# Moving the step-size clamp and the dt·x product from the load phase into the scan phase, one batch at a time

A Trainium2 kernel in raw Bass, reviewed for correctness before it was run.

## The reference

~~~python
import numpy as np
import jax
import jax.numpy as jnp
def _softmax(x, axis=-1):
    return jax.nn.softmax(x, axis=axis)
def _gelu(x):
    return jax.nn.gelu(x, approximate=True)
def _silu(x):
    return jax.nn.silu(x)
def _sigmoid(x):
    return jax.nn.sigmoid(x)
def _layernorm(x, axis=-1, eps=1e-05):
    m = jnp.mean(x, axis=axis, keepdims=True)
    v = jnp.var(x, axis=axis, keepdims=True)
    return (x - m) / jnp.sqrt(v + eps)
def _scatter_add(tgt, idx, src, axis=0):
    return tgt.at[idx].add(src)
def _segment_sum(src, seg, n):
    return jax.ops.segment_sum(src, seg, n)
kernel_name = 'mk_seq_preln_d1_jaxref_r4_2655cb'
def setup_inputs(seed: int=0):
    np.random.seed(seed)
    _w = jnp.asarray
    def _L0_attn_setup():
        import jax, jax.numpy as jnp
        import numpy as np
        B_, L_, D_, N_ = (16, 256, 256, 8)
        def soft_clamp(x, mn, mx, sharp):
            c = (mx + mn) / 2.0
            r = (mx - mn) / 2.0
            xn = (x - c) / (r + 1e-08)
            return jnp.tanh(xn * sharp) / sharp * r + c
        def _forward(x, W_dt, b_dt, W_B, W_C, A_log, D_param):
            Bb, L, D = x.shape
            N = W_B.shape[0]
            dt = soft_clamp(jax.nn.softplus(jnp.einsum('bld,ed->ble', x, W_dt) + b_dt), 0.001, 0.1, 0.5)
            Bp = jnp.einsum('bld,nd->bln', x, W_B)
            Cp = jnp.einsum('bld,nd->bln', x, W_C)
            A = -jnp.exp(soft_clamp(A_log, -5.0, 5.0, 0.5))
            def step(h, inp):
                t, x_t, dt_t, B_t, C_t = inp
                dA = jnp.exp(soft_clamp(dt_t[:, :, None] * A[None], -8.0, 8.0, 0.5))
                h = h * dA + (dt_t * x_t)[:, :, None] * B_t[:, None, :]
                hnorm = jnp.sqrt(jnp.sum(h.astype(jnp.float32) ** 2, axis=(1, 2), keepdims=True))
                scale = jnp.minimum(20.0 / (hnorm + 1e-08), 1.0).astype(h.dtype)
                h = jnp.where(t % 10 == 0, h * scale, h)
                y = jnp.einsum('bdn,bn->bd', h, C_t) + D_param * x_t
                return (h, y)
            h0 = jnp.zeros((Bb, D, N), dtype=x.dtype)
            ts = jnp.arange(L)
            xs = (ts, jnp.swapaxes(x, 0, 1), jnp.swapaxes(dt, 0, 1), jnp.swapaxes(Bp, 0, 1), jnp.swapaxes(Cp, 0, 1))
            _, ys = jax.lax.scan(step, h0, xs)
            return jnp.swapaxes(ys, 0, 1)
        key = jax.random.key(seed)
        ks = jax.random.split(key, 6)
        x = jax.random.normal(ks[0], (B_, L_, D_), dtype=jnp.float32)
        W_dt = jax.random.normal(ks[1], (D_, D_), dtype=jnp.float32) * 0.02
        b_dt = jnp.full((D_,), -2.0, dtype=jnp.float32)
        W_B = jax.random.normal(ks[2], (N_, D_), dtype=jnp.float32) * (1.0 / np.sqrt(D_))
        W_C = jax.random.normal(ks[3], (N_, D_), dtype=jnp.float32) * (1.0 / np.sqrt(D_))
        A_log = jax.random.normal(ks[4], (D_, N_), dtype=jnp.float32) * 0.1
        D_param = jnp.full((D_,), 0.1, dtype=jnp.float32)
        return {'x': x, 'W_dt': W_dt, 'b_dt': b_dt, 'W_B': W_B, 'W_C': W_C, 'A_log': A_log, 'D_param': D_param}
    _L0_attn_in = _L0_attn_setup()
    def _L0_ffn_setup():
        import jax, jax.numpy as jnp
        import numpy as np
        S, B, D = (256, 2, 256)
        E, TOPK = (15, 3)
        F = 256
        FS = 512
        def _uinit(k, shape, out_dim):
            std = out_dim ** (-0.5)
            return jax.random.uniform(k, shape, jnp.float32, -std, std)
        key = jax.random.key(seed)
        ks = jax.random.split(key, 10)
        return {'x': jax.random.normal(ks[0], (S, B, D), jnp.float32), 'gate_w': jax.random.normal(ks[1], (E, D), jnp.float32) * D ** (-0.5), 'fc1_w': _uinit(ks[2], (E, 2 * F, D), 2 * F), 'fc1_b': _uinit(ks[3], (E, 2 * F), 2 * F), 'geglu_mult': jnp.ones((E, F), jnp.float32), 'fc2_w': _uinit(ks[4], (E, D, F), D), 'fc2_b': _uinit(ks[5], (E, D), D), 's_fc1_w': _uinit(ks[6], (2 * FS, D), 2 * FS), 's_fc1_b': _uinit(ks[7], (2 * FS,), 2 * FS), 's_geglu_mult': jnp.ones((FS,), jnp.float32), 's_fc2_w': _uinit(ks[8], (D, FS), D), 's_fc2_b': _uinit(ks[9], (D,), D)}
    _L0_ffn_in = _L0_ffn_setup()
    _d = {'L0_attn_x': _L0_attn_in['x'], 'L0_attn_W_dt': _L0_attn_in['W_dt'], 'L0_attn_b_dt': _L0_attn_in['b_dt'], 'L0_attn_W_B': _L0_attn_in['W_B'], 'L0_attn_W_C': _L0_attn_in['W_C'], 'L0_attn_A_log': _L0_attn_in['A_log'], 'L0_attn_D_param': _L0_attn_in['D_param'], 'L0_ffn_gate_w': _L0_ffn_in['gate_w'], 'L0_ffn_fc1_w': _L0_ffn_in['fc1_w'], 'L0_ffn_fc1_b': _L0_ffn_in['fc1_b'], 'L0_ffn_geglu_mult': _L0_ffn_in['geglu_mult'], 'L0_ffn_fc2_w': _L0_ffn_in['fc2_w'], 'L0_ffn_fc2_b': _L0_ffn_in['fc2_b'], 'L0_ffn_s_fc1_w': _L0_ffn_in['s_fc1_w'], 'L0_ffn_s_fc1_b': _L0_ffn_in['s_fc1_b'], 'L0_ffn_s_geglu_mult': _L0_ffn_in['s_geglu_mult'], 'L0_ffn_s_fc2_w': _L0_ffn_in['s_fc2_w'], 'L0_ffn_s_fc2_b': _L0_ffn_in['s_fc2_b']}
    _x0 = _d['L0_attn_x']
    _d['L0_attn_x'] = jax.random.normal(jax.random.fold_in(jax.random.key(seed), 1), (8, 1024, 256), dtype=_x0.dtype)
    del _x0
    return _d
def reference(L0_attn_x, L0_attn_W_dt, L0_attn_b_dt, L0_attn_W_B, L0_attn_W_C, L0_attn_A_log, L0_attn_D_param, L0_ffn_gate_w, L0_ffn_fc1_w, L0_ffn_fc1_b, L0_ffn_geglu_mult, L0_ffn_fc2_w, L0_ffn_fc2_b, L0_ffn_s_fc1_w, L0_ffn_s_fc1_b, L0_ffn_s_geglu_mult, L0_ffn_s_fc2_w, L0_ffn_s_fc2_b):
    def _L0_attn_ref(x, W_dt, b_dt, W_B, W_C, A_log, D_param):
        import jax, jax.numpy as jnp
        import numpy as np
        B_, L_, D_, N_ = (16, 256, 256, 8)
        def soft_clamp(x, mn, mx, sharp):
            c = (mx + mn) / 2.0
            r = (mx - mn) / 2.0
            xn = (x - c) / (r + 1e-08)
            return jnp.tanh(xn * sharp) / sharp * r + c
        def _forward(x, W_dt, b_dt, W_B, W_C, A_log, D_param):
            Bb, L, D = x.shape
            N = W_B.shape[0]
            dt = soft_clamp(jax.nn.softplus(jnp.einsum('bld,ed->ble', x, W_dt) + b_dt), 0.001, 0.1, 0.5)
            Bp = jnp.einsum('bld,nd->bln', x, W_B)
            Cp = jnp.einsum('bld,nd->bln', x, W_C)
            A = -jnp.exp(soft_clamp(A_log, -5.0, 5.0, 0.5))
            def step(h, inp):
                t, x_t, dt_t, B_t, C_t = inp
                dA = jnp.exp(soft_clamp(dt_t[:, :, None] * A[None], -8.0, 8.0, 0.5))
                h = h * dA + (dt_t * x_t)[:, :, None] * B_t[:, None, :]
                hnorm = jnp.sqrt(jnp.sum(h.astype(jnp.float32) ** 2, axis=(1, 2), keepdims=True))
                scale = jnp.minimum(20.0 / (hnorm + 1e-08), 1.0).astype(h.dtype)
                h = jnp.where(t % 10 == 0, h * scale, h)
                y = jnp.einsum('bdn,bn->bd', h, C_t) + D_param * x_t
                return (h, y)
            h0 = jnp.zeros((Bb, D, N), dtype=x.dtype)
            ts = jnp.arange(L)
            xs = (ts, jnp.swapaxes(x, 0, 1), jnp.swapaxes(dt, 0, 1), jnp.swapaxes(Bp, 0, 1), jnp.swapaxes(Cp, 0, 1))
            _, ys = jax.lax.scan(step, h0, xs)
            return jnp.swapaxes(ys, 0, 1)
        return _forward(x, W_dt, b_dt, W_B, W_C, A_log, D_param)
    def _L0_ffn_ref(x, gate_w, fc1_w, fc1_b, geglu_mult, fc2_w, fc2_b, s_fc1_w, s_fc1_b, s_geglu_mult, s_fc2_w, s_fc2_b):
        import jax, jax.numpy as jnp
        import numpy as np
        S, B, D = (256, 2, 256)
        E, TOPK = (15, 3)
        F = 256
        FS = 512
        def _uinit(k, shape, out_dim):
            std = out_dim ** (-0.5)
            return jax.random.uniform(k, shape, jnp.float32, -std, std)
        s, b, d = x.shape
        xt = x.reshape(-1, d)
        T = xt.shape[0]
        logits = xt @ gate_w.T
        scores = jax.nn.softmax(logits, axis=-1)
        topk_w, topk_idx = jax.lax.top_k(scores, TOPK)
        topk_w = topk_w / (jnp.sum(topk_w, axis=-1, keepdims=True) + 1e-20)
        comb = jnp.zeros((T, E), xt.dtype).at[jnp.arange(T)[:, None], topk_idx].add(topk_w)
        h = jnp.einsum('td,efd->etf', xt, fc1_w) + fc1_b[:, None, :]
        xh, g = (h[..., :F], h[..., F:])
        a = jax.nn.gelu(g, approximate=False) * xh * geglu_mult[:, None, :]
        yexp = jnp.einsum('etf,edf->etd', a, fc2_w) + fc2_b[:, None, :]
        y = jnp.einsum('etd,te->td', yexp, comb)
        hs = xt @ s_fc1_w.T + s_fc1_b
        xs, gs = (hs[..., :FS], hs[..., FS:])
        as_ = jax.nn.gelu(gs, approximate=False) * xs * s_geglu_mult
        ys = as_ @ s_fc2_w.T + s_fc2_b
        return (y + ys).reshape(s, b, d)
    x = L0_attn_x
    x = x + _L0_attn_ref(_layernorm(x, axis=-1), L0_attn_W_dt, L0_attn_b_dt, L0_attn_W_B, L0_attn_W_C, L0_attn_A_log, L0_attn_D_param)
    x = x + _L0_ffn_ref(_layernorm(x, axis=-1), L0_ffn_gate_w, L0_ffn_fc1_w, L0_ffn_fc1_b, L0_ffn_geglu_mult, L0_ffn_fc2_w, L0_ffn_fc2_b, L0_ffn_s_fc1_w, L0_ffn_s_fc1_b, L0_ffn_s_geglu_mult, L0_ffn_s_fc2_w, L0_ffn_s_fc2_b)
    return x
_drawn_inputs = setup_inputs
def setup_inputs(seed=0):
    import zlib
    import numpy as np
    out = dict(_drawn_inputs(seed))
    spreads = {'L0_attn_b_dt': (-2.0, 0.2),
     'L0_attn_D_param': (0.10000000149011612, 0.6),
     'L0_ffn_geglu_mult': (1.0, 0.6),
     'L0_ffn_s_geglu_mult': (1.0, 0.6)}
    factors = {'L0_ffn_fc1_b': 8.0, 'L0_ffn_fc2_b': 3.311, 'L0_ffn_s_fc1_b': 8.0}
    for name, (base, spread) in spreads.items():
        noise = np.random.default_rng([zlib.crc32(name.encode()), seed]).standard_normal(out[name].shape)
        drawn = base * np.exp(spread * noise) if base else spread * noise
        out[name] = jnp.asarray(drawn.astype(out[name].dtype))
    for name, factor in factors.items():
        out[name] = (out[name] * factor).astype(out[name].dtype)
    return out
~~~

## The kernel before

This version passed the check below.

Parts that the change does not touch are left out, as marked.

~~~python
from contextlib import ExitStack
import concourse.bass as bass
from concourse import mybir
F32 = mybir.dt.float32
I32 = mybir.dt.int32
U32 = mybir.dt.uint32
BF16 = mybir.dt.bfloat16
ALU = mybir.AluOpType
ACT = mybir.ActivationFunctionType
AX = mybir.AxisListType
ds = bass.ds
P = 128
EPS = 1e-5
DT_MID, DT_HALF = (0.1 + 0.001) / 2.0, (0.1 - 0.001) / 2.0
SHARP = 0.5
A_HALF = 5.0
DA_HALF = 8.0
NORM_MAX = 20.0
NORM2_SURE = 399.9
SEG = 10
TOPK = 3
SLOTS = 4
SLOTS_LOG = 2
class Memory:
    pass
def model_kernel(nc, x, W_dt_t, b_dt, W_bc_t, A_log, D_param, gate_t, fc1_t, fc1_b, mult_t, fc2_t,
                 fc2_b, s_fc1_t, s_fc1_b, s_mult, s_fc2_t, s_fc2_b, out):
    NB, T, D = x.shape
    N = A_log.shape[1]
    E, F = mult_t.shape[1], mult_t.shape[0]
    FS = s_mult.shape[0]
    TOK = NB * T
    TILES = TOK // P
    KD = D // P
    XT = TOK * TOPK // P + E
    XT += -XT % 8
    R = KD * N
    NSEG = T // SEG
    TAIL = T - NSEG * SEG
    NORMS = -(-T // SEG)
    Q = 32
    GT = 4
    GROUPS = TILES // GT
# ... lines 44 to 47 left out
    x_skip = nc.dram_tensor("x_skip", (TOK, D), F32, kind="Internal").ap()
    x_mid = nc.dram_tensor("x_mid", (TOK, D), F32, kind="Internal").ap()
    x_norm = nc.dram_tensor("x_norm", (TOK, D), F32, kind="Internal").ap()
    row_choice = nc.dram_tensor("row_choice", (XT * P, 1), F32, kind="Internal").ap()
    choice_out = nc.dram_tensor("choice_out", (TOK * SLOTS + XT * P, D), F32, kind="Internal").ap()
    with ExitStack() as ctx:
        def sb(name, shape, dt=F32):
            return ctx.enter_context(nc.sbuf_tensor(name, shape, dt))
        phase_sems = []
        phase_no = [0]
        def sem(name):
            phase_sems.append(nc.alloc_semaphore(f"{name}_of{phase_no[0]}"))
            return phase_sems[-1]
        passed = ctx.enter_context(nc.semaphore("passed"))
        def settle(eng):
            eng.sem_inc(passed, 1)
        def wait(eng, signal, count):
            if not isinstance(count, int) or count > 0:
                eng.wait_ge(signal, count)
        def rounds(eng, n, body):
            body(0)
            with eng.Fori(1, n) as i:
                body(i)
        def steps(eng, n, body, unroll):
            rounds = n // unroll
            for c in range(unroll):
# ... lines 74 to 77 left out
            for c in range(unroll):
                body(rounds - 1, c, (rounds - 1) * unroll + c)
        def pairwise(eng, n, body):
            for j in range(2):
                body(j, j)
# ... lines 83 to 94 left out
        bank = ctx.enter_context(nc.psum_tensor("bank", [P, 8, 512], F32))
# ... lines 96 to 108 left out
        KS = FS // P
        GN = GT * P
        G1 = 10
        def shared_expert(phase_sb, weights, g0, n, to, summed_up=None):
# ... lines 113 to 197 left out
            def gelus(act, j, s):
                for i in range(KS):
                    c = j * KS + i
                    act.wait_ge(gate_done, c + 1)
                    wait(act, glu_made, c - 1)
                    settle(act)
                    act.activation(sgel[i % 2][:], bank[:, 2 * (i % 2), :], ACT.Gelu,
                                   bias=sb1[:, KS + i:KS + i + 1]).then_inc(gelu_made, 1)
            def glu_part(dve, j, s, i):
                c = j * KS + i
                dve.wait_ge(x_done, c + 1)
                dve.wait_ge(gelu_made, c + 1)
                wait(dve, o_done, 2 * (j - 1))
                settle(dve)
                dve.scalar_tensor_tensor(sglu[s][:, i, :], bank[:, 2 * (i % 2) + 1, :], sb1[:, i:i + 1],
                                         sgel[i % 2][:], ALU.add, ALU.mult).then_inc(glu_made, 1)
            def glus(dve, j, s):
                for i in range(KS):
# ... lines 216 to 227 left out
            (sh.load_xa, sh.move, sh.move_last, sh.products, sh.copy_xT, sh.gelus, sh.glu_part, sh.glus, sh.add_out) = (
                load_xa, move, move_last, products, copy_xT, gelus, glu_part, glus, add_out)
            return sh
        with ExitStack() as part:
            def sb(name, shape, dt=F32):
                return part.enter_context(nc.sbuf_tensor(name, shape, dt))
            a_neg = sb("a_neg", [P, KD, N])
            pick = sb("pick", [3 * Q, N, P], BF16)
            pick_c = sb("pick_c", [3 * Q, N], BF16)
            bc3 = sb("bc3", [3 * Q, TOK], BF16)
            c_tok = sb("c_tok", [P, TILES, N])
            iota_i = sb("iota_i", [P, E], I32)
            in_bounds = sb("in_bounds", [P, NORMS])
            weights_part = ExitStack()
            def sb(name, shape, dt=F32):
                return weights_part.enter_context(nc.sbuf_tensor(name, shape, dt))
            wdt = sb("wdt", [P, KD, D])
            wbc = sb("wbc", [P, KD, 3 * Q])
            dbc = sb("dbc", [P, D])
            bdt = sb("bdt", [P, KD])
            tanh_bias = sb("tanh_bias", [P, 1])
            one_col = sb("one_col", [P, 1])
            pick_f = sb("pick_f", [3 * Q, Q])
            load_part = ExitStack()
            def sb(name, shape, dt=F32):
                return load_part.enter_context(nc.sbuf_tensor(name, shape, dt))
            CH = GT * P
            xin = [sb(f"xin{c}", [P, GT, D]) for c in range(4)]
            xn = [sb(f"xn{s}", [P, GT, D]) for s in range(2)]
            dx = [sb(f"dx{s}", [P, GT, D]) for s in range(2)]
            stats = [sb(f"stats{s}", [P, GT, 6]) for s in range(2)]
            meanvar = [sb(f"meanvar{s}", [P, GT, 2]) for s in range(2)]
            rstd = [sb(f"rstd{s}", [P, GT]) for s in range(2)]
            mag = [sb(f"mag{s}", [P, KD, CH]) for s in range(2)]
            top = [sb(f"top{s}", [3 * Q, CH], BF16) for s in range(2)]
            rest = [sb(f"rest{s}", [3 * Q, CH]) for s in range(2)]
            mid = [sb(f"mid{s}", [3 * Q, CH], BF16) for s in range(2)]
            c_loaded = sem("c_loaded")
            c_made = sem("c_made")
            c_a = sem("c_a")
            x_loaded, skip_stored = sems("x_loaded", 4), sems("skip_stored", 4)
            (projected, mag_made, e_made, l_made, pos_made, sp_made, top_made, rest_made, mid_made,
             parts_made, c_turned, c_kept) = [sem(n) for n in (
                 "projected", "mag_made", "e_made", "l_made", "pos_made", "sp_made", "top_made", "rest_made",
                 "mid_made", "parts_made", "c_turned", "c_kept")]
            tanh_made, dt_made, g_made = sem("tanh_made"), sem("dt_made"), sem("g_made")
            NG = 8
            GW = KD * TOK // NG
            (stats_made, aggregated, eps_added, rstd_made, xn_made, xn_turned, xT_written, dx_made,
             skip_made) = [sem(n) for n in (
                 "stats_made", "aggregated", "eps_added", "rstd_made", "xn_made", "xn_turned", "xT_written", "dx_made",
                 "skip_made")]
            with nc.Block() as block:
                @block.sync
                def _(sp):
                    sp.dma_start(wdt[:], W_dt_t.rearrange("(k p) e -> p k e", p=P)).then_inc(c_loaded, 16)
                    sp.wait_ge(c_made, 1)
                    for q in range(3):
                        for k in range(KD):
                            sp.dma_start(wbc[:, k, q * Q:q * Q + 2 * N], W_bc_t[k * P:(k + 1) * P, :])\
                              .then_inc(c_loaded, 16)
                    sp.dma_start(dbc[:], D_param.partition_broadcast(P)).then_inc(c_loaded, 16)
                    with nc.allow_non_contiguous_dma(reason="small constants, once"):
                        sp.dma_start(bdt[:], b_dt.rearrange("(k p) -> p k", p=P)).then_inc(c_loaded, 16)
                    sp.dma_start(a_neg[:], A_log.rearrange("(k p) n -> p k n", p=P)).then_inc(c_loaded, 16)
# ... lines 293 to 304 left out
                def _(pool):
# ... lines 306 to 310 left out
                    pool.memset(half[:], 0.5).then_inc(c_made, 1)
                    pool.memset(tanh_bias[:], -DT_MID * SHARP / (DT_HALF + 1e-8)).then_inc(c_made, 1)
                    pool.memset(one_col[:], 1.0).then_inc(c_made, 1)
                    pool.iota(iota_i[:], pattern=[[1, E]], base=0, channel_multiplier=0).then_inc(c_made, 1)
# ... lines 315 to 336 left out
                    def add_log(j, s):
# ... lines 338 to 340 left out
                        dt_j = dtT[:, :, ds(j * CH, CH)]
                        pool.tensor_tensor(dt_j, dt_j, mag[s][:], ALU.add).then_inc(sp_made, 1)
                    def step(it, c, g):
                        rstds(g, c % 2)
# ... lines 345 to 354 left out
                def _(dve):
# ... lines 356 to 379 left out
                    def times_d(g, s):
                        dve.wait_ge(xn_made, g + 1)
                        wait(dve, skip_made, g - 1)
                        dve.tensor_tensor(dx[s][:], xn[s][:], dbc[:].unsqueeze(1).to_broadcast([P, GT, D]), ALU.mult)\
                           .then_inc(dx_made, 1)
                    def positive(j, s):
                        dve.wait_ge(projected, j + 1)
                        settle(dve)
                        for e in range(KD):
                            last = dve.tensor_scalar(dtT[:, e, ds(j * CH, CH)], bank[:, 2 * s + e, :], bdt[:, e:e + 1],
# ... lines 390 to 418 left out
                        if not isinstance(g, int) or g > 2:
                            parts(g - 3, 1 - s)
                        if not isinstance(g, int) or g > 3:
                            keep_c(g - 4)
                    steps(dve, GROUPS, step, 4)
                    for j in (GROUPS - 2, GROUPS - 1):
                        positive(j, j % 2)
                        parts(j - 1, 1 - j % 2)
                        keep_c(j - 2)
                    parts(GROUPS - 1, 1)
                    keep_c(GROUPS - 2)
                    keep_c(GROUPS - 1)
                    def finish(i):
                        part_i = arena_dt[:, ds(i * GW, GW)]
                        x_i = arena_x[:, ds(i * GW, GW)]
                        dve.wait_ge(tanh_made, i + 1)
                        dve.tensor_scalar(part_i, part_i, DT_HALF / SHARP, DT_MID, ALU.mult, ALU.add)\
                           .then_inc(dt_made, 1)
                        dve.wait_ge(dt_made, i + 1)
                        dve.tensor_tensor(x_i, x_i, part_i, ALU.mult).then_inc(g_made, 1)
                    with dve.Fori(0, NG) as i:
                        finish(i)
                @block.tensor
                def _(pe):
                    pe.wait_ge(c_made, 16)
                    pe.wait_ge(c_loaded, 160)
                    def turn(g, s):
                        pe.wait_ge(xn_made, g + 1)
                        wait(pe, xT_written, g)
                        for k in range(KD):
                            for i in range(GT):
                                last = pe.transpose(bank[:, 5 + k, i * P:(i + 1) * P], xn[s][:, i, k * P:(k + 1) * P],
                                                    ident[:])
                        last.then_inc(xn_turned, 1)
# ... lines 453 to 484 left out
                def _(act):
                    act.wait_ge(c_loaded, 160)
                    act.activation(a_neg[:], a_neg[:], ACT.Tanh, scale=SHARP / (A_HALF + 1e-8)).then_inc(c_a, 1)
                    act.wait_ge(c_a, 1)
                    act.activation(a_neg[:], a_neg[:], ACT.Exp, scale=A_HALF / SHARP).then_inc(c_a, 1)
                    act.wait_ge(c_a, 2)
                    act.mul(a_neg[:], a_neg[:], -SHARP / (DA_HALF + 1e-8)).then_inc(c_a, 1)
                    act.wait_ge(c_a, 3)
                    act.preload_act_table_set("natural_log_exp_and_others")
# ... lines 494 to 496 left out
                    def logs(j, s):
# ... lines 498 to 500 left out
                        act.wait_ge(pos_made, j + 1)
                        wait(act, sp_made, j - 1)
                        settle(act)
                        for e in range(KD):
                            last = act.activation(mag[s][:, e, :], bank[:, 2 * s + e, :], ACT.Abs, bias=bdt[:, e:e + 1])
                        last.then_inc(mag_made, 1)
                        act.wait_ge(mag_made, j + 1)
                        act.activation(mag[s][:], mag[s][:], ACT.Exp, scale=-1.0).then_inc(e_made, 1)
                        act.wait_ge(e_made, j + 1)
                        act.activation(mag[s][:], mag[s][:], ACT.Ln, bias=one_col[:, 0:1]).then_inc(l_made, 1)
                        act.wait_ge(rest_made, j + 1)
                        act.activation(mid[s][:], rest[s][:], ACT.Copy).then_inc(mid_made, 1)
                    def step(it, c, g):
                        copy_xT(g)
                        if not isinstance(g, int) or g > 1:
                            logs(g - 2, c % 2)
                    steps(act, GROUPS, step, 4)
                    logs(GROUPS - 2, 0)
                    logs(GROUPS - 1, 1)
                    act.wait_ge(sp_made, GROUPS)
                    with act.Fori(0, NG) as i:
                        part_i = arena_dt[:, ds(i * GW, GW)]
                        act.activation(part_i, part_i, ACT.Tanh, bias=tanh_bias[:, 0:1],
                                       scale=SHARP / (DT_HALF + 1e-8)).then_inc(tanh_made, 1)
            load_part.close()
            end_phase()
            weights_part.close()
            gT = arena_x[:, :].rearrange("p (k b t) -> p k b t", k=KD, b=NB)
            dtT4 = arena_dt[:, :].rearrange("p (k b t) -> p k b t", k=KD, b=NB)
            bc3v = bc3[:, :].rearrange("r (b t) -> r b t", b=NB)
            fast_part = ExitStack()
            def sb(name, shape, dt=F32):
                return fast_part.enter_context(nc.sbuf_tensor(name, shape, dt))
            TB = T // P
            PAIRS = TB // 2
            TH = T // 2
            decay = [sb(f"decay{s}", [P, KD, T]) for s in range(2)]
            state = [sb(f"state{s}", [P, KD, T]) for s in range(2)]
            b_all = [[sb(f"b_all{s}_{hf}", [P, TH]) for hf in range(2)] for s in range(2)]
            sq = [sb(f"state_sq{s}", [P, KD, NORMS]) for s in range(2)]
            y_acc = [sb(f"y_acc{s}", [P, TB, D]) for s in range(2)]
            all_in = sb("all_in", [P, 1])
            tanh_made, decay_made, b_spread, b_copied, u_made = (
                sem("z_tanh"), sem("decay_made"), sem("b_spread"), sem("b_copied"), sem("u_made"))
            scanned, turned, y_added, sq_made, sq_summed = (
                sem("scanned"), sem("turned"), sem("y_added"), sem("sq_made"), sem("sq_summed"))
            norms_checked, bounds_clear, checked = sem("norms_checked"), sem("bounds_clear"), sem("checked")
            acc_loaded, acc_stored = sems("acc_loaded"), sems("acc_stored")
            UNITS = NB * N
            with nc.Block() as block:
                def units(eng, body):
                    def pair(it):
                        for bs in range(2):
                            for n in range(N):
                                body(it * 2 + bs, bs, n, it * (2 * N) + bs * N + n)
                    rounds(eng, NB // 2, pair)
                @block.scalar
                def _(act):
                    act.preload_act_table_set("exp_and_others")
                    def square(n, j):
                        s = n % 2
                        act.wait_ge(scanned, j + 1)
                        wait(act, sq_summed, j - 1)
                        act.activation(sq[s][:], state[s][:, :, 0:T:SEG], ACT.Square).then_inc(sq_made, 1)
                    def body(b, bs, n, j):
                        s = n % 2
                        for hf in range(2):
                            act.wait_ge(b_spread, 2 * j + hf + 1)
                            wait(act, u_made, 2 * (j - 2) + hf + 1)
                            act.activation(b_all[s][hf][:], bank[:, hf, :], ACT.Copy).then_inc(b_copied, 1)
                        wait(act, scanned, j - 1)
                        settle(act)
                        for k in range(KD):
                            last = act.activation(decay[s][:, k, :],
                                                  dtT4[:, k, ds(b, 1), :].rearrange("p o t -> p (o t)"),
                                                  ACT.Tanh, scale=a_neg[:, k, n:n + 1])
                        last.then_inc(tanh_made, 1)
                        act.wait_ge(tanh_made, j + 1)
                        act.activation(decay[s][:], decay[s][:], ACT.Exp, scale=DA_HALF / SHARP)\
                           .then_inc(decay_made, 1)
                        if not isinstance(j, int) or j > 0:
                            square(n + N - 1, j - 1)
                    units(act, body)
                    square(N - 1, UNITS - 1)
                @block.gpsimd
                def _(pool):
                    def body(b, bs, n, j):
                        s = n % 2
                        for hf in range(2):
                            pool.wait_ge(b_copied, 2 * j + hf + 1)
                            wait(pool, turned, PAIRS * (j - 2) + (hf + 1) * (PAIRS // 2))
                            wait(pool, sq_made, j - 1)
                            settle(pool)
                            pool.tensor_tensor(
                                state[s][:, :, hf * TH:(hf + 1) * TH],
                                gT[:, :, ds(b, 1), hf * TH:(hf + 1) * TH].rearrange("p k o t -> p k (o t)"),
                                b_all[s][hf][:].unsqueeze(1).to_broadcast([P, KD, TH]), ALU.mult).then_inc(u_made, 1)
                    units(pool, body)
                @block.tensor
                def _(pe):
                    def spread(b, n, j):
                        for hf in range(2):
                            wait(pe, b_copied, 2 * (j - 1) + hf + 1)
                            pe.matmul(bank[:, hf, :], pick[:, n, :],
                                      bc3v[:, ds(b, 1), hf * TH:(hf + 1) * TH].rearrange("r o t -> r (o t)"),
                                      start=True, stop=True).then_inc(b_spread, 1)
                    def turn(n, j):
                        s = n % 2
                        pe.wait_ge(scanned, j + 1)
                        for p in range(PAIRS):
                            wait(pe, y_added, PAIRS * (j - 1) + p + 1)
                            settle(pe)
                            for i in range(2):
                                for k in range(KD):
# ... lines 615 to 618 left out
                    def add_squares(b, bs, n, j):
                        pe.wait_ge(sq_made, j + 1)
                        if n == 0:
                            wait(pe, norms_checked, b - 1)
                            settle(pe)
                        for k in range(KD):
                            last = pe.matmul(bank[:, 6 + bs, 0:NORMS], ones[:], sq[n % 2][:, k, :],
                                             start=(n == 0 and k == 0), stop=(n == N - 1 and k == KD - 1))
                        last.then_inc(sq_summed, 1)
                    spread(0, 0, 0)
# ... lines 629 to 638 left out
                    for j in range(2 * N):
                        body(j // N, j // N, j % N, j)
                    with pe.Fori(1, NB // 2 - 1) as it:
                        for i in range(2 * N):
                            body(it * 2 + i // N, i // N, i % N, it * (2 * N) + i)
                    for j in range(UNITS - 2 * N, UNITS):
                        body(j // N, j // N % 2, j % N, j)
                    add_squares(NB - 1, 1, N - 1, UNITS - 1)
                @block.vector
                def _(dve):
                    dve.memset(in_bounds[:], 1.0).then_inc(bounds_clear, 1)
                    dve.wait_ge(bounds_clear, 1)
                    def check(b, bs):
                        dve.wait_ge(sq_summed, (b + 1) * N)
                        settle(dve)
                        dve.scalar_tensor_tensor(in_bounds[:], bank[:, 6 + bs, 0:NORMS], NORM2_SURE, in_bounds[:],
                                                 ALU.is_le, ALU.min).then_inc(norms_checked, 1)
                        dve.wait_ge(norms_checked, b + 1)
                    def add_y(b, bs, n, j):
                        s = n % 2
                        if n == 0:
                            dve.wait_ge(acc_loaded[bs], (b - bs) * 8 + 16)
                        for p in range(PAIRS):
                            dve.wait_ge(turned, PAIRS * j + p + 1)
                            wait(dve, y_added, PAIRS * (j - 1) + p + 1)
                            for i in range(2):
                                block_no = 2 * p + i
                                last = dve.scalar_tensor_tensor(
                                    y_acc[bs][:, block_no, :], bank[:, 2 + p, i * D:(i + 1) * D],
                                    c_tok[:, ds(b * TB + block_no, 1), n:n + 1].rearrange("p o n -> p (o n)"),
                                    y_acc[bs][:, block_no, :], ALU.mult, ALU.add)
                            last.then_inc(y_added, 1)
                    def body(b, bs, n, j):
                        s = n % 2
                        dve.wait_ge(decay_made, j + 1)
                        dve.wait_ge(u_made, 2 * j + 2)
                        for k in range(KD):
                            last = dve.tensor_tensor_scan(state[s][:, k, :], decay[s][:, k, :], state[s][:, k, :],
                                                          0.0, ALU.mult, ALU.add)
                        last.then_inc(scanned, 1)
                        if n == 2 and (not isinstance(j, int) or b > 0):
                            check(b - 1, 1 - bs)
                        if not isinstance(j, int) or j > 0:
                            if n == 0:
                                add_y(b - 1, 1 - bs, N - 1, j - 1)
                            else:
                                add_y(b, bs, n - 1, j - 1)
                    units(dve, body)
                    add_y(NB - 1, 1, N - 1, UNITS - 1)
                    check(NB - 1, 1)
                    dve.tensor_reduce(all_in[:], in_bounds[:], AX.X, ALU.min).then_inc(checked, 1)
                    dve.wait_ge(checked, 1)
                    dve.tensor_scalar(out_of_bounds[:], all_in[:], 0.5, None, ALU.is_lt).then_inc(checked, 1)
                    dve.wait_ge(checked, 2)
                @block.sync
                def _(sp):
                    def rows_of(t, b):
                        return t[ds(b * T, T), :].rearrange("(i p) d -> p i d", p=P)
                    def load(b, bs, earlier):
                        if earlier:
# ... lines 699 to 705 left out
                    store(0, 0)
                    with sp.Fori(1, NB // 2) as it:
                        load(it * 2, 0, True)
                        store(it * 2 - 1, 1)
                        load(it * 2 + 1, 1, True)
                        store(it * 2, 0)
                    store(NB - 1, 1)
                    for bs in range(2):
                        sp.wait_ge(acc_stored[bs], 16 * (NB // 2))
            fast_part.close()
            end_phase()
            rescaled = nc.values_load(out_of_bounds[0:1, 0:1], min_val=0, max_val=1)
            with nc.If(rescaled > 0):
                nc.all_engine_barrier()
                scan_part = ExitStack()
                def sb(name, shape, dt=F32):
                    return scan_part.enter_context(nc.sbuf_tensor(name, shape, dt))
                W = R * NB
# ... lines 724 to 730 left out
                h_last = sb("h_last", [P, W])
                norm2 = sb("norm2", [P, NB])
                norm = sb("norm", [P, NB])
                scale = sb("scale", [P, NB])
                z_made, tanh_z, dA_made, scanned = sems("z_made"), sems("tanh_z"), sems("dA_made"), sems("scanned")
                b_spread, c_spread, u_made, hc_made = sem("b_spread"), sem("c_spread"), sem("u_made"), sem("hc_made")
# ... lines 737 to 741 left out
                pick_c_all = sb("pick_c_all", [3 * Q, N, P], BF16)
                def rows(buf, L):
                    return buf[:, 0:W * L].rearrange("p (k n b t) -> p k n b t", k=KD, n=N, b=NB)
                def flat_rows(buf, L):
                    return buf[:, 0:W * L].rearrange("p (r b t) -> p r b t", r=R, b=NB)
                HN = N // 2
                def spread(half_no, first_bank, L):
                    return bank[:, first_bank + half_no, 0:HN * NB * L].rearrange("p (n b t) -> p n b t", n=HN, b=NB)
                with nc.Block() as block:
                    def segments(eng, body):
                        def pair(it):
                            for s in range(2):
                                body(it, s, it * 2 + s, SEG)
# ... lines 755 to 757 left out
                    def _(pool):
                        def body(it, s, seg, L):
# ... lines 760 to 766 left out
                            pool.wait_ge(norm2_made, seg + 1)
                            pool.tensor_tensor(norm[:], norm2[:], half[:, 0:NB], ALU.pow).then_inc(norm_made, 1)
                        segments(pool, body)
                    @block.scalar
                    def _(act):
                        act.preload_act_table_set("exp_and_others")
                        def body(it, s, seg, L):
                            z = dA[s][:, 0:W * L]
                            act.wait_ge(z_made[s], it + 1)
                            act.activation(z, z, ACT.Tanh).then_inc(tanh_z[s], 1)
                            act.wait_ge(tanh_z[s], it + 1)
                            act.activation(z, z, ACT.Exp, scale=DA_HALF / SHARP).then_inc(dA_made[s], 1)
                        segments(act, body)
                    @block.tensor
# ... lines 781 to 804 left out
                    def _(dve):
# ... lines 806 to 809 left out
                        def body(it, s, seg, L):
# ... lines 811 to 824 left out
                            h3 = flat_rows(h, L)
                            def grid(buf):
                                return buf[:].rearrange("p (r b) -> p r b", r=R)
                            dve.tensor_tensor(grid(t1), grid(h_last), d3[:, :, :, 0], ALU.mult).then_inc(decayed, 1)
                            dve.wait_ge(decayed, seg + 1)
                            dve.wait_ge(u_made, seg + 1)
                            dve.tensor_tensor(grid(h0), grid(t1), u3[:, :, :, 0], ALU.add).then_inc(h0_made, 1)
                            dve.memset(d3[:, :, :, 0], 0.0).then_inc(dA_cut, 1)
                            dve.wait_ge(h0_made, seg + 1)
                            dve.tensor_tensor(sq[:], h0[:], h0[:], ALU.mult).then_inc(sq_made, 1)
                            dve.wait_ge(sq_summed, seg + 1)
                            dve.tensor_reduce(norm2[:], bank[:, 4, 0:W].rearrange("p (r b) -> p b r", r=R), AX.X,
# ... lines 837 to 839 left out
                            dve.wait_ge(eps_in, seg + 1)
                            dve.reciprocal(scale[:], norm[:]).then_inc(inv_made, 1)
                            dve.wait_ge(inv_made, seg + 1)
                            dve.tensor_scalar(scale[:], scale[:], NORM_MAX, 1.0, ALU.mult, ALU.min).then_inc(scale_made, 1)
                            dve.wait_ge(scale_made, seg + 1)
                            dve.tensor_tensor(u3[:, :, :, 0], grid(h0), scale[:].unsqueeze(1).to_broadcast([P, R, NB]),
                                              ALU.mult).then_inc(h0_in, 1)
                            dve.wait_ge(h0_in, seg + 1)
                            dve.wait_ge(dA_cut, seg + 1)
# ... lines 849 to 870 left out
                def sb(name, shape, dt=F32):
                    return turn_part.enter_context(nc.sbuf_tensor(name, shape, dt))
# ... lines 873 to 912 left out
        with ExitStack() as part:
            def sb(name, shape, dt=F32):
                return part.enter_context(nc.sbuf_tensor(name, shape, dt))
# ... lines 916 to 920 left out
            chosen = choice_part.enter_context(
                nc.sbuf_tensor("chosen", [P, TILES, TOPK, E], F32))
            route_part = ExitStack()
            def sb(name, shape, dt=F32):
                return route_part.enter_context(nc.sbuf_tensor(name, shape, dt))
# ... lines 926 to 949 left out
            with nc.Block() as block:
# ... lines 951 to 966 left out
                def _(pool):
                    def keep(g, s):
# ... lines 969 to 973 left out
                        pool.tensor_copy(best_f[:, here, :], best_at[s][:, :, 0:TOPK]).then_inc(kept, 1)
                    def pair(it):
                        for s in range(2):
                            g = it * 2 + s
# ... lines 978 to 994 left out
                def _(pe):
                    pe.wait_ge(gate_loaded, 16)
                    def logits(g, s):
# ... lines 998 to 1004 left out
                        last.then_inc(logit_done, 1)
                    def pair(it):
                        for s in range(2):
                            g = it * 2 + s
# ... lines 1009 to 1021 left out
                def _(act):
                    act.preload_act_table_set("exp_and_others")
                    def pair(it):
                        for s in range(2):
                            g = it * 2 + s
# ... lines 1027 to 1121 left out
            def sb(name, shape, dt=F32):
                return rank_part.enter_context(nc.sbuf_tensor(name, shape, dt))
# ... lines 1124 to 1145 left out
            HT = TILES // 2
            with nc.Block() as block:
# ... lines 1148 to 1153 left out
                def _(pool):
# ... lines 1155 to 1162 left out
                    pool.iota(tno_i[:], pattern=[[1, XT]], base=0, channel_multiplier=0).then_inc(r_pool, 1)
                    pool.iota(unused_i[:], pattern=[[1, XT]], base=SLOTS * TOK, channel_multiplier=XT).then_inc(r_pool, 1)
                    pool.wait_ge(r_pool, 3)
                    pool.tensor_copy(step_f[:], step_i[:]).then_inc(r_pool, 1)
# ... lines 1167 to 1223 left out
            def sb(name, shape, dt=F32):
                return part.enter_context(nc.sbuf_tensor(name, shape, dt))
# ... lines 1226 to 1229 left out
            def sb(name, shape, dt=F32):
                return shared_part.enter_context(nc.sbuf_tensor(name, shape, dt))
# ... lines 1232 to 1242 left out
            LOADS = max(n for n in range(1, G1) if E * D % n == 0)
            W1P, W2P = E * 2 * F // LOADS, E * D // LOADS
            assert (G1 - 1) // 2 * 2 <= LOADS
            with nc.Block() as block:
# ... lines 1247 to 1314 left out
                def _(dve):
# ... lines 1316 to 1324 left out
                    for k in range(KD):
                        rows_k = w2[:, k, :].rearrange("p (e d) -> p e d", e=E)
                        dve.tensor_tensor(rows_k, rows_k, wmul[:, k, :].unsqueeze(2).to_broadcast([P, E, D]),
                                          ALU.mult).then_inc(w_scaled, 1)
                    sh.add_out(dve, G1 - 1, (G1 - 1) % 2)
            shared_part.close()
            end_phase()
            exp_part = ExitStack()
            def sb(name, shape, dt=F32):
                return exp_part.enter_context(nc.sbuf_tensor(name, shape, dt))
            NB4 = 8
            TR = NB4 // 2
# ... lines 1337 to 1354 left out
            with nc.Block() as block:
# ... lines 1356 to 1360 left out
                def _(pool):
# ... lines 1362 to 1380 left out
                    AHEAD = NB4 - 2
# ... lines 1382 to 1473 left out
                def _(dve):
# ... lines 1475 to 1478 left out
                    dve.wait_ge(ids_made, 2)
                    dve.tensor_scalar(tokens[:], tokens[:], TOK - 1, None, ALU.min).then_inc(ids_made, 1)
                    def add_bias(c, j):
                        s = c % 2
# ... lines 1483 to 1487 left out
                    def gate_glu(c, j):
# ... lines 1489 to 1491 left out
                        wait(dve, glu_turned, j - 1)
                        dve.tensor_tensor(glu[s][:], hid[s][:, 0:F], act_g[s][:], ALU.mult).then_inc(glu_made, 1)
                    def take_y(c, it, j):
                        e_no = dve.value_load(tile_expert[0:1, ds(j, 1)], min_val=0, max_val=E - 1)
# ... lines 1496 to 1512 left out
            def sb(name, shape, dt=F32):
                return part.enter_context(nc.sbuf_tensor(name, shape, dt))
# ... lines 1515 to 1521 left out
            RING = 4
# ... lines 1523 to 1527 left out
            def place(g):
                return order.index(g)
            def summed_up(eng, j):
                eng.wait_ge(summed[TOPK - 1], GT * (place(G1 + j) + 1))
            sh = shared_expert(sb, shared_weights, G1, G2, out_rows, summed_up)
            with nc.Block() as block:
# ... lines 1534 to 1625 left out
def kernel(**inputs):
# ... lines 1627 to 1652 left out
    for name, value in laid.items():
        value = np.ascontiguousarray(value)
        arrays["in_" + name] = value
        args[name] = nc.dram_tensor("in_" + name, value.shape, _mybir.dt.from_np(value.dtype), kind="ExternalInput").ap()
    shape = a["L0_attn_x"].shape
    args["out"] = nc.dram_tensor("out_0", shape, _mybir.dt.float32, kind="ExternalOutput").ap()
# ... lines 1659 to 1662 left out
~~~

## The change

The load phase used to end with a serial tail: tanh over all of `arena_dt` on ScalarE, then the affine step and the product with `arena_x` on VectorE. This version drops that tail and does the work per batch inside the scan phase, one batch ahead of its use. ScalarE takes the tanh at `n == 1`, VectorE the affine step at `n == 2`, and GpSimd the product in two halves at `n` 4 and 6. Batch 0 is prepared before the unit loop. The last pair of batches is peeled off the loop so that nothing is prepared past the end.

~~~diff
--- before.py
+++ after.py
@@ -237,16 +237,16 @@
             bc3 = sb("bc3", [3 * Q, TOK], BF16)
             c_tok = sb("c_tok", [P, TILES, N])
             iota_i = sb("iota_i", [P, E], I32)
             in_bounds = sb("in_bounds", [P, NORMS])
+            tanh_bias = sb("tanh_bias", [P, 1])
             weights_part = ExitStack()
             def sb(name, shape, dt=F32):
                 return weights_part.enter_context(nc.sbuf_tensor(name, shape, dt))
             wdt = sb("wdt", [P, KD, D])
             wbc = sb("wbc", [P, KD, 3 * Q])
             dbc = sb("dbc", [P, D])
             bdt = sb("bdt", [P, KD])
-            tanh_bias = sb("tanh_bias", [P, 1])
             one_col = sb("one_col", [P, 1])
             pick_f = sb("pick_f", [3 * Q, Q])
             load_part = ExitStack()
             def sb(name, shape, dt=F32):
@@ -269,11 +269,8 @@
             (projected, mag_made, e_made, l_made, pos_made, sp_made, top_made, rest_made, mid_made,
              parts_made, c_turned, c_kept) = [sem(n) for n in (
                  "projected", "mag_made", "e_made", "l_made", "pos_made", "sp_made", "top_made", "rest_made",
                  "mid_made", "parts_made", "c_turned", "c_kept")]
-            tanh_made, dt_made, g_made = sem("tanh_made"), sem("dt_made"), sem("g_made")
-            NG = 8
-            GW = KD * TOK // NG
             (stats_made, aggregated, eps_added, rstd_made, xn_made, xn_turned, xT_written, dx_made,
              skip_made) = [sem(n) for n in (
                  "stats_made", "aggregated", "eps_added", "rstd_made", "xn_made", "xn_turned", "xT_written", "dx_made",
                  "skip_made")]
@@ -427,18 +424,8 @@
                         keep_c(j - 2)
                     parts(GROUPS - 1, 1)
                     keep_c(GROUPS - 2)
                     keep_c(GROUPS - 1)
-                    def finish(i):
-                        part_i = arena_dt[:, ds(i * GW, GW)]
-                        x_i = arena_x[:, ds(i * GW, GW)]
-                        dve.wait_ge(tanh_made, i + 1)
-                        dve.tensor_scalar(part_i, part_i, DT_HALF / SHARP, DT_MID, ALU.mult, ALU.add)\
-                           .then_inc(dt_made, 1)
-                        dve.wait_ge(dt_made, i + 1)
-                        dve.tensor_tensor(x_i, x_i, part_i, ALU.mult).then_inc(g_made, 1)
-                    with dve.Fori(0, NG) as i:
-                        finish(i)
                 @block.tensor
                 def _(pe):
                     pe.wait_ge(c_made, 16)
                     pe.wait_ge(c_loaded, 160)
@@ -516,13 +503,8 @@
                             logs(g - 2, c % 2)
                     steps(act, GROUPS, step, 4)
                     logs(GROUPS - 2, 0)
                     logs(GROUPS - 1, 1)
-                    act.wait_ge(sp_made, GROUPS)
-                    with act.Fori(0, NG) as i:
-                        part_i = arena_dt[:, ds(i * GW, GW)]
-                        act.activation(part_i, part_i, ACT.Tanh, bias=tanh_bias[:, 0:1],
-                                       scale=SHARP / (DT_HALF + 1e-8)).then_inc(tanh_made, 1)
             load_part.close()
             end_phase()
             weights_part.close()
             gT = arena_x[:, :].rearrange("p (k b t) -> p k b t", k=KD, b=NB)
@@ -545,19 +527,31 @@
             scanned, turned, y_added, sq_made, sq_summed = (
                 sem("scanned"), sem("turned"), sem("y_added"), sem("sq_made"), sem("sq_summed"))
             norms_checked, bounds_clear, checked = sem("norms_checked"), sem("bounds_clear"), sem("checked")
             acc_loaded, acc_stored = sems("acc_loaded"), sems("acc_stored")
+            dt_tanh, dt_made, g_made = sem("dt_tanh"), sem("dt_made"), sem("g_made")
             UNITS = NB * N
+            def batch_of(buf, b):
+                return buf[:, :, ds(b, 1), :].rearrange("p k o t -> p k (o t)")
             with nc.Block() as block:
                 def units(eng, body):
                     def pair(it):
                         for bs in range(2):
                             for n in range(N):
                                 body(it * 2 + bs, bs, n, it * (2 * N) + bs * N + n)
-                    rounds(eng, NB // 2, pair)
+                    pair(0)
+                    with eng.Fori(1, NB // 2 - 1) as it:
+                        pair(it)
+                    pair(NB // 2 - 1)
+                def more(b):
+                    return not isinstance(b, int) or b + 1 < NB
                 @block.scalar
                 def _(act):
                     act.preload_act_table_set("exp_and_others")
+                    def clamp_dt(b):
+                        act.activation(batch_of(dtT4, b), batch_of(dtT4, b), ACT.Tanh, bias=tanh_bias[:, 0:1],
+                                       scale=SHARP / (DT_HALF + 1e-8)).then_inc(dt_tanh, 1)
+                    clamp_dt(0)
                     def square(n, j):
                         s = n % 2
                         act.wait_ge(scanned, j + 1)
                         wait(act, sq_summed, j - 1)
@@ -567,8 +561,10 @@
                         for hf in range(2):
                             act.wait_ge(b_spread, 2 * j + hf + 1)
                             wait(act, u_made, 2 * (j - 2) + hf + 1)
                             act.activation(b_all[s][hf][:], bank[:, hf, :], ACT.Copy).then_inc(b_copied, 1)
+                        if n == 0:
+                            act.wait_ge(dt_made, b + 1)
                         wait(act, scanned, j - 1)
                         settle(act)
                         for k in range(KD):
                             last = act.activation(decay[s][:, k, :],
@@ -579,23 +575,37 @@
                         act.activation(decay[s][:], decay[s][:], ACT.Exp, scale=DA_HALF / SHARP)\
                            .then_inc(decay_made, 1)
                         if not isinstance(j, int) or j > 0:
                             square(n + N - 1, j - 1)
+                        if n == 1 and more(b):
+                            clamp_dt(b + 1)
                     units(act, body)
                     square(N - 1, UNITS - 1)
                 @block.gpsimd
                 def _(pool):
+                    def times_dt(b, k):
+                        pool.wait_ge(dt_made, b + 1)
+                        settle(pool)
+                        g_k = gT[:, k, ds(b, 1), :].rearrange("p o t -> p (o t)")
+                        pool.tensor_tensor(g_k, g_k, dtT4[:, k, ds(b, 1), :].rearrange("p o t -> p (o t)"), ALU.mult)\
+                            .then_inc(g_made, 1)
+                    for k in range(KD):
+                        times_dt(0, k)
                     def body(b, bs, n, j):
                         s = n % 2
                         for hf in range(2):
                             pool.wait_ge(b_copied, 2 * j + hf + 1)
                             wait(pool, turned, PAIRS * (j - 2) + (hf + 1) * (PAIRS // 2))
                             wait(pool, sq_made, j - 1)
+                            if n == 0 and hf == 0:
+                                pool.wait_ge(g_made, KD * (b + 1))
                             settle(pool)
                             pool.tensor_tensor(
                                 state[s][:, :, hf * TH:(hf + 1) * TH],
                                 gT[:, :, ds(b, 1), hf * TH:(hf + 1) * TH].rearrange("p k o t -> p k (o t)"),
                                 b_all[s][hf][:].unsqueeze(1).to_broadcast([P, KD, TH]), ALU.mult).then_inc(u_made, 1)
+                        if n in (4, 6) and more(b):
+                            times_dt(b + 1, (n - 4) // 2)
                     units(pool, body)
                 @block.tensor
                 def _(pe):
                     def spread(b, n, j):
@@ -653,8 +663,14 @@
                         settle(dve)
                         dve.scalar_tensor_tensor(in_bounds[:], bank[:, 6 + bs, 0:NORMS], NORM2_SURE, in_bounds[:],
                                                  ALU.is_le, ALU.min).then_inc(norms_checked, 1)
                         dve.wait_ge(norms_checked, b + 1)
+                    def make_dt(b):
+                        dve.wait_ge(dt_tanh, b + 1)
+                        settle(dve)
+                        dve.tensor_scalar(batch_of(dtT4, b), batch_of(dtT4, b), DT_HALF / SHARP, DT_MID, ALU.mult,
+                                          ALU.add).then_inc(dt_made, 1)
+                    make_dt(0)
                     def add_y(b, bs, n, j):
                         s = n % 2
                         if n == 0:
                             dve.wait_ge(acc_loaded[bs], (b - bs) * 8 + 16)
@@ -682,8 +698,10 @@
                             if n == 0:
                                 add_y(b - 1, 1 - bs, N - 1, j - 1)
                             else:
                                 add_y(b, bs, n - 1, j - 1)
+                        if n == 2 and more(b):
+                            make_dt(b + 1)
                     units(dve, body)
                     add_y(NB - 1, 1, N - 1, UNITS - 1)
                     check(NB - 1, 1)
                     dve.tensor_reduce(all_in[:], in_bounds[:], AX.X, ALU.min).then_inc(checked, 1)
~~~

## The check

The check is the build for the chip, then a run in the instruction-level simulator with its race detector on. The run must end, and the outputs must be finite and agree with the reference within bounds. The ways it can end:

A. it passes
B. a data race: two accesses to the same memory (SBUF, PSUM or DRAM) that nothing orders, a PSUM bank conflict among them
C. a semaphore race: a wait that different increments can meet, or an increment or clear that is not ordered with a wait and can change what the wait sees
D. deadlock or hang: instructions wait on each other for ever, whether the build finds the cycle, the simulator stops, or the run times out
E. NaN or inf turns up in an output or on the way
F. wrong values: finite, but they differ from the reference by more than the check allows
G. a read of memory that was never written or still holds another tile's data, or an access out of bounds
H. the build refuses the kernel: no space, an operand or instruction that the hardware rules do not allow, or a check of the builder such as low-precision accumulation
I. the chip stops the program with an error

## The review, before the run

**`dtT4`, batch b (highest risk).**
- ScalarE writes it in `clamp_dt(b)`. VectorE rewrites it in `make_dt(b)` after `dve.wait_ge(dt_tanh, b + 1)`.
- ScalarE's decay tanh reads it after `act.wait_ge(dt_made, b + 1)` at `n == 0`, followed by `settle(act)`. Units `n > 0` follow in program order.
- GpSimd reads it in `times_dt` after `pool.wait_ge(dt_made, b + 1)`.
- Each batch is rewritten once by each engine, and work one batch ahead touches other bytes. The views are strided over `k`, but existing code already depends on exact strided overlap: GpSimd writes one time half of `state` while TensorE may still read the other.

**`gT`, batch b.**
- GpSimd is the only writer and reader in this phase.
- Different Q7 cores do not matter, since every operand keeps its partitions. The read after write is also guarded by `pool.wait_ge(g_made, KD * (b + 1))` at `n == 0 and hf == 0`, before either half is read.

**Counts, NB = 8, KD = 2.**
- `units` runs `pair(0)`, then `it` = 1 and 2, then `pair(3)`.
- `more(b)` is true for b = 0 and 1 (integers), 2 to 5 (registers) and 6. It is false for 7.
- With the call for batch 0, `dt_tanh` and `dt_made` each end at 8 and `g_made` at 16. The largest waits are 8, 8 and 16.
- In the loop `b + 1` is at most 6, so `ds(b + 1, 1)` stays in bounds.
- Each of these semaphores has one incrementing engine, working in order, so no wait can be met by the wrong increment.

**Deadlock.**
- `clamp_dt(0)` has no semaphore wait. `make_dt(0)`, `times_dt(0, k)` and the first decay follow from it.
- At `n == 2` VectorE has already waited for that unit's `decay_made`, which ScalarE raises after `clamp_dt(b + 1)`. `make_dt(b + 1)` therefore finds `dt_tanh` ready.
- GpSimd at `n == 4` waits for a VectorE step of unit 2. That step needs `u_made` only through unit 2, which GpSimd issued earlier.
- The `n == 0` waits of batch b+1 refer to work placed at `n` 1 to 6 of batch b. No cycle appears.

**Phase boundary.**
- ScalarE no longer waits for `sp_made` to reach `GROUPS`, so GpSimd's last add into `dtT` is ordered only by the block exit and `end_phase()`.
- The old tail relied on the same thing: nothing shown waited on `g_made`, yet GpSimd read `gT` in the next phase, and that version passed.
- `tanh_bias` is now allocated in `part`, so it outlives `weights_part.close()`. Its memset is unchanged.

**Peeling.** The integer `pair(3)` takes every `isinstance` branch correctly: `check`, `square` and `add_y` see j ≥ 48 and b ≥ 6. TensorE already peels its last pair, and its unit order is unchanged.

**Tables, shapes, numerics.**
- Tanh, Exp, Square and Copy all work under `exp_and_others`; the Trainium skill's "ScalarE: Activation LUTs" lists tanh in that set.
- The constants and per-element operations are the same as before.
- The fallback scan runs after all eight batches are finished, so it sees the same `dt` and `g`.
- The three register-addressed operands of `times_dt` match the old `finish`.

**Space.**
- The scan phase is the SBUF peak. Two arenas of 64 KiB, about 21 KB in `part` and about 59 KB in `fast_part` come to roughly 211,100 bytes per partition.
- The Trainium skill's "SBUF — State Buffer" gives about 208 KiB usable, or 212,992 bytes. The identity, ones and small constants come out of the remaining 1.9 KB.
- `tanh_bias` adds 4 bytes, or perhaps 32 with padding. That should fit, but the global allocations are not shown.

**Least trusted.** The unwaited last `sp_made` across the phase boundary, then the SBUF margin. Use of `NG` or `GW` in an unshown line would also break the build, though both look local to the removed tail.

Chances: A 0.88, B 0.035, C 0.02, D 0.015, E 0.005, F 0.01, G 0.01, H 0.02, I 0.005.

Forecast: A.

## The result

The version passed the check.

## Which parts matter

Each of these was run through the same check:

- the change without its part at lines 273 to 524 (from `tanh_made, dt_made, g_made = sem("tanh_made"), sem("dt_made"), sem("g_`) of the kernel before: gave wrong values ("output 0 (8, 1024, 256): relative error 4.748e-01 (under 2e-2 is asked for); farthest at (3, 507, 186): -4.511913776397705 for -11.4041748046875")

## Why

**One clamp and one product per element.** The old tail rewrote all of `arena_dt` and `arena_x` in place. The new `clamp_dt`, `make_dt` and `times_dt` rewrite the same storage through `dtT4` and `gT`, also in place. The removal and the addition must therefore go together.

The run without the part at lines 273 to 524 shows this. It kept the old tail beside the new work and gave wrong values, with relative error 4.748e-01. Read from the code, `dt` went through tanh and the affine step twice, and x was multiplied by `dt` and then by the re-clamped `dt`. A first `dt` lies between about 0.004 and 0.1495, so a second clamp returns about 0.007 to 0.126. The drive shrinks by that factor, which agrees in direction with -4.51 against -11.40; the value of that element was not worked out. The waits in that version were still met, so only the comparison caught it.

**The chain for batch b.**
- ScalarE raises `dt_tanh` and VectorE waits with `dve.wait_ge(dt_tanh, b + 1)`.
- VectorE raises `dt_made`. ScalarE waits with `act.wait_ge(dt_made, b + 1)`, and GpSimd waits for the same count in `times_dt`.
- GpSimd raises `g_made` twice per batch and waits for `KD * (b + 1)` before the first half of `n == 0`.
- Over eight batches the totals are 8, 8 and 16, equal to the largest waits. Each semaphore has one incrementing engine.

The `dt_made` wait matters most for batch 0. There `wait(act, scanned, j - 1)` has a negative count and is skipped, so no other line shown orders the first decay tanh after `make_dt(0)`. Dropping the wait would leave that read unordered (not run).

**The last batch.** `more(b)` returns true for any register value. With the old `rounds(eng, NB // 2, pair)`, batch 7 would come as a register, and `clamp_dt(b + 1)` would address batch 8 of 8. The peeled `pair(NB // 2 - 1)` makes b an integer there, so nothing is issued past the end. The unpeeled form was not run.

**Where the steps sit in a batch.** ScalarE issues `clamp_dt(b + 1)` at the end of unit 1. VectorE reaches `make_dt(b + 1)` at the end of unit 2, after that unit's `decay_made`, which ScalarE raises later than the clamp. GpSimd asks for the result in unit 4 at the earliest.

The distance has a limit. Suppose the clamp stood at the end of unit 4. ScalarE would first reach `square` for unit 3, which waits for unit 3's scan. In VectorE's code that scan comes after `make_dt`, which would be waiting for the clamp. Each would wait for the other (not run).

**Phase boundary.** `act.wait_ge(sp_made, GROUPS)` is gone, so in the lines shown GpSimd's last add into `dtT` is ordered before `clamp_dt(0)` only by the block's exit and `end_phase()`. The old version already used that boundary for `gT`: VectorE wrote it at the end of one block, GpSimd read it in the next, and no wait shown names `g_made`.

**Lifetime.** `tanh_bias` is now read after `weights_part.close()`. Its move into `part` keeps its storage alive. Left where it was, it would be read after release (not run).

**Not settled.** The body of `end_phase()` and the body of TensorE's unit (in lines 629 to 638) are not printed. The pass shows that they suffice for this check, not how.

## On a chip

The pass does not show what the new GpSimd products cost on a chip: the Trainium skill, "SBUF — State Buffer", says a VectorE instruction with two SBUF inputs contends with a GpSimd instruction that reads SBUF, which costs time and not values. Agreement of the chip's Tanh and Exp tables with the simulator's was not run either.

## The review in hindsight

The forecast was right. The deciding step was counting `dt_tanh`, `dt_made` and `g_made` over `pair(0)`, the loop and `pair(3)`, together with the table of `more(b)`, which shows that nothing is issued for batch 8. The unwaited last `sp_made` was closed by a sound comparison with the old use of `gT` across the same boundary.

Two steps were thinner than they read. The deadlock argument says VectorE's step in unit 2 "needs `u_made` only through unit 2". Before `make_dt`, that body also runs `check` (from batch 1 on), which waits for `sq_summed`, and `add_y`, which waits for `turned`, so TensorE belongs in the chain. "The scan phase is the SBUF peak" was stated without a sum for the fallback scan, which also allocates while `part`, and so `tanh_bias`, is alive.

"Each batch is rewritten once by each engine" is the property that the left-out run broke, but the review did not say that it depends on removing the old tail.

## What to carry to other kernels

When an in-place step moves from one phase to another, check that the old place is gone as well as that the new one is right. Applying it twice can satisfy every wait and still give wrong values, as the run with the old tail kept shows. When work is done one trip ahead, count increments against waits over the first, middle and last trips. Check that the test which stops the look-ahead can tell the last trip from a register-held one.
